# A change to a kernel

A Trainium2 kernel in raw Bass. Each change is traced through the code before it is run; then its result is given, and at the end why.

## The inputs

From the reference program:

~~~python
kernel_name = 'mk_adj_preln_d2_adj_r2_45198a'
_drawn_inputs = setup_inputs
def setup_inputs(seed: int=0):
    np.random.seed(seed)
    _w = jnp.asarray
    def _rec_inputs():
        import jax
        import jax.numpy as jnp
        _gk = jax.random.key(seed)
        x = -0.000929 + 1 * jax.random.normal(jax.random.fold_in(_gk, 1), (4096, 128), jnp.float32)
        _a = jax.random.bernoulli(jax.random.fold_in(_gk, 2), 0.000488281, (4096, 4096))
        _a = jnp.logical_or(_a, jnp.swapaxes(_a, -1, -2))
        _a = jnp.logical_or(_a, jnp.eye(4096, dtype=bool))
        adj = _a.astype(jnp.int32)
        return (x, adj)
    x, adj = _rec_inputs()
    def _L0_gnn_setup():
        import jax, jax.numpy as jnp
        import numpy as np
        from jax import lax
        N = 4096
        D = 128
        CHUNK = 128
        key = jax.random.key(seed)
        k1, k2 = jax.random.split(key)
        x = jax.random.normal(k1, (N, D), dtype=jnp.float32)
        adj = jax.random.randint(k2, (N, N), 0, 2, dtype=jnp.int32)
        return {'x': x, 'adj': adj}
    _L0_gnn_all = _L0_gnn_setup()
    _L0_gnn_in = {k: v for k, v in _L0_gnn_all.items() if k in ()}
    del _L0_gnn_all
    def _L1_gnn_setup():
        import jax, jax.numpy as jnp
        import numpy as np
        N = 6144
        IN_DIM = 128
        OUT_DIM = 128
        LR_SLOPE = 0.01
        NEG_INF = -9e+16
        key = jax.random.key(seed)
        k1, k2, k3, k4 = jax.random.split(key, 4)
        emb_mat = jax.random.normal(k1, (N, IN_DIM), dtype=jnp.float32)
        adj_mat = jax.random.randint(k2, (N, N), 0, 2, dtype=jnp.int32)
        W = jax.random.normal(k3, (OUT_DIM, IN_DIM), dtype=jnp.float32) * (2.0 / (IN_DIM + OUT_DIM)) ** 0.5
        a = jax.random.normal(k4, (2 * OUT_DIM, 1), dtype=jnp.float32) * (2.0 / (2 * OUT_DIM + 1)) ** 0.5
        return {'emb_mat': emb_mat, 'adj_mat': adj_mat, 'W': W, 'a': a}
    _L1_gnn_all = _L1_gnn_setup()
    _L1_gnn_in = {k: v for k, v in _L1_gnn_all.items() if k in ('W', 'a')}
    del _L1_gnn_all
    return {'x': x, 'adj': adj, 'L1_gnn_W': _L1_gnn_in['W'], 'L1_gnn_a': _L1_gnn_in['a']}
def setup_inputs(seed=0):
    import zlib
    import numpy as np
    out = dict(_drawn_inputs(seed))
    spreads = {}
    factors = {}
    for name, (base, spread) in spreads.items():
        noise = np.random.default_rng([zlib.crc32(name.encode()), seed]).standard_normal(out[name].shape)
        drawn = base * np.exp(spread * noise) if base else spread * noise
        out[name] = jnp.asarray(drawn.astype(out[name].dtype))
    for name, factor in factors.items():
        out[name] = (out[name] * factor).astype(out[name].dtype)
    return out
~~~

## The kernel

This version passes the check below. Parts that the changes do not touch are left out, as marked.

~~~python
import concourse.bass as bass
from concourse import mybir
from contextlib import ExitStack
import itertools
F32, I32 = mybir.dt.float32, mybir.dt.int32
BF16, F16 = mybir.dt.bfloat16, mybir.dt.float16
ALU = mybir.AluOpType
ACT = mybir.ActivationFunctionType
AX = mybir.AxisListType.X
P = 128
N = 4096
T = N // P
D = 128
HALF = N // 2
GROUPS = 256
BITS = N // GROUPS
LEVELS = 3
SLOTS = 16
BLOCKS = 5
EDGES = BLOCKS * P
SHARE = BLOCKS - 1
MOST = 4
GBLOCKS = SHARE * MOST + 1
E2 = EDGES + 2
ROWLEN = D + 2
WHOLE = SHARE * P
CHUNK = (WHOLE, WHOLE, P)
RING = 6
EW = D + 1
NEG_SLOPE = 0.01
EPS = 1e-5
HMAX = 64.0
BIG = 1e30
MASKED = -9e16
PAIRS = T // 2
OFF = 0.375
BASE = OFF * OFF
GROUPED = (1, 1, 2, 2, 2, 2, 2, 2, 1, 1)
GROUP_PAIRS = [list(range(sum(GROUPED[:g]), sum(GROUPED[:g + 1]))) for g in range(len(GROUPED))]
GROUP_OF = [g for g, n in enumerate(GROUPED) for _ in range(n)]
BACK = {2: [0], 3: [1], 15: [12], 16: [13], 17: [14], 18: [15], **{p + 3: [p] for p in range(2, 12)}}
EARLY = 2
SQ = 2
A0, A1, A2, A3, A4 = 1, 1, 0, 0, 1
B0, B1, B2, B3, B4 = 1, 1, 1, 1, 1
LAST = 22
DIAGW = GROUPS + T - 1
C_ID, C_ROW1, C_PB = 0, P, 2 * P
C_S = C_PB + BLOCKS * MOST
C_P1 = C_S + SLOTS
C_E0 = C_P1 + 1
C_BASE = C_E0 + 1
C_NARROW = C_BASE + MOST
NARROW = (("code_w", BITS * P), ("key_row", GROUPS), ("ones_b", P), ("diag_w", P), ("diag_c", DIAGW + 1),
          ("tri", P), ("iota_e", EDGES), ("shift_w", 2 * P), ("cut_w", 2 * P), ("ones_h", P))
CONSTS = C_NARROW + sum(n for _, n in NARROW) // 2
def constants():
    import numpy as np
    p = np.arange(P, dtype=np.float32)[:, None]
    c = np.zeros((P, C_NARROW), np.float32)
    c[:, C_ID:C_ID + P] = np.eye(P)
    c[:, C_ROW1:C_ROW1 + P] = np.arange(P)[None] + 1
    c[:, C_PB:C_PB + BLOCKS * MOST] = p + P * (np.arange(BLOCKS * MOST) % BLOCKS)[None]
    c[:, C_S:C_S + SLOTS] = np.arange(SLOTS)[None]
    c[:, C_P1:C_P1 + 1] = p + 1
    c[0, C_E0] = 1
    c[:, C_BASE:C_BASE + MOST] = SHARE * P * np.arange(MOST)[None]
    n = {name: np.zeros((P, width), np.float32) for name, width in NARROW}
    for k in range(BITS):
# ... lines 70 to 83 left out
    def bits(name):
        if name in ("code_w", "key_row", "ones_b", "diag_w", "diag_c"):
            return (n[name].view(np.uint32) >> 16).astype(np.uint16)
        return n[name].astype(np.float16).view(np.uint16)
    narrow = np.ascontiguousarray(np.concatenate([bits(name) for name, _ in NARROW], axis=1))
    return np.concatenate([c, narrow.view(np.float32)], axis=1)
class Chain:
    def __init__(self, eng, sem):
        self.eng, self.sem, self.n, self.seen = eng, sem, 0, 0
        eng.sem_inc(sem)
        eng.sem_clear(sem)
    def did(self, ins):
        ins.then_inc(self.sem, 1)
        self.n += 1
        return self.n
    def need(self, n):
        if self.seen < n:
            self.eng.wait_ge(self.sem, n)
            self.seen = n
    def then(self, ins):
        self.need(self.did(ins))
    def wait(self):
        self.need(self.n)
def build(nc, x, adj, W, a, consts, out, h_rows, e_rows):
    ctx = ExitStack()
    with ctx:
        def sb(name, shape, dt=F32):
            return ctx.enter_context(nc.sbuf_tensor(name, shape, dt))
        def ps(name, cols):
            return ctx.enter_context(nc.psum_tensor(name, [P, cols], F32))
        def sem(name):
            return ctx.enter_context(nc.semaphore(name))
# ... lines 116 to 122 left out
        def narrow(name, dt):
            at = C_NARROW + sum(itertools.takewhile(lambda n: n, (0 if m == name else n for m, n in NARROW))) // 2
            return cst[:, at:at + dict(NARROW)[name] // 2].bitcast(dt)
        code_w = narrow("code_w", BF16).rearrange("p (k r) -> p k r", k=BITS)
        key_row, ones_b, diag_w, diag_c = (narrow(name, BF16) for name in ("key_row", "ones_b", "diag_w", "diag_c"))
# ... lines 128 to 131 left out
        X = sb("X", [P, T, D])
        H = sb("H", [P, T, D])
        EN = sb("EN", [P, T, D + 2])
        G = sb("G", [P, 2, GBLOCKS, EW])
# ... lines 136 to 165 left out
        V = sb("V", [P, T, 20], F16)
        NV = sb("NV", [P, MOST, 20], F16)
# ... lines 168 to 175 left out
        S = sb("S", [P, 2, 2, BLOCKS, P])
# ... lines 177 to 180 left out
        WX = sb("WX", [P, D + 2])
# ... lines 182 to 201 left out
        O = sb("O", [P, 2, D])
# ... lines 203 to 213 left out
        aggT = h1T
        front_ps = ps("front_ps", 1024)
        key_ps = front_ps[:, 0:512]
        emb_ps = front_ps[:, 512:1024]
        list_ps = ps("list_ps", 512)
        gt_ps = ps("gt_ps", 1024)
        back_ps = ps("back_ps", 1024)
        seg_ps = ps("seg_ps", 512)
        LB = list_ps[:, 8:8 + 20 * BLOCKS * MOST].rearrange("p (b v) -> p b v", v=20)
        above_ps = list_ps[:, 8 + 20 * BLOCKS * MOST:8 + 20 * (BLOCKS + 1) * MOST].rearrange("p (u v) -> p u v", v=20)
# ... lines 224 to 253 left out
        def settled(eng, who):
            eng.sem_inc(passed[who])
# ... lines 256 to 262 left out
        gadj_in, gadj_used, gmax1_made, gprob_made = (sem(n) for n in ("gadj_in", "gadj_used", "gmax1_made", "gprob_made"))
        gt_ready, gprob_ready = sem("gt_ready"), sem("gprob_ready")
        gprobT_ps, gprobT_saved, gnum_made, gout_made, gout_stored = (sem(n) for n in ("gprobT_ps", "gprobT_saved", "gnum_made", "gout_made", "gout_stored"))
        block = ctx.enter_context(nc.Block())
        x_v = x.rearrange("(p t) d -> p t d", t=T)
        out_v = out.rearrange("(p t) d -> p t d", t=T)
        h_v = h_rows.rearrange("(p t) d -> p t d", t=T)
        e_v = e_rows.rearrange("(p t) d -> p t d", t=T)
        adj_v = adj.rearrange("(p t) n -> p t n", t=T)
        diag_v = adj.rearrange("r n -> (r n)")[0:N * N:N + 1].rearrange("(p t) -> p t", t=T)
        def wait(eng, s, value):
            if isinstance(value, int) and value <= 0:
                return
            eng.wait_ge(s, value)
        def span(g):
            return GROUP_PAIRS[g][0] * 2, len(GROUP_PAIRS[g]) * 2
        def closes(s):
            return next((g for g, pairs in enumerate(GROUP_PAIRS) if pairs[-1] == s), None)
        def back(s):
            return BACK.get(s, [])
        def turns(s, cuts, backs):
            if not cuts or not backs:
                return cuts + backs
            if closes(s) is None:
                return [cuts[0], backs[0], cuts[1], backs[1], backs[2], cuts[2]]
            return [cuts[0], cuts[1], backs[0], backs[1], backs[2], cuts[2]]
        order = []
        for s in range(LAST):
            first = [("cut", q * 3 + j) for q in BACK.get(s + 1, []) for j in range(3)]
            then = [("back", p * 3 + j) for p in BACK.get(s, []) for j in range(3)]
            order += turns(s, first, then)
        job = {what: n for n, what in enumerate(order)}
        def bank(kind, k):
            return back_ps[:, job[kind, k] % 2 * 512:(job[kind, k] % 2 + 1) * 512]
        def emptied(kind, k):
            kind, k = order[job[kind, k] - 2] if job[kind, k] >= 2 else ("cut", -1)
            return cut_saved if kind == "cut" else back_saved, k + 1
        def chunk(k):
            return k // 3, k % 3, CHUNK[k % 3]
        def place(t):
            g = GROUP_OF[t // 2]
            return g, t - span(g)[0]
        def rows(g, half):
            return G_last if half == 0 and g == len(GROUPED) - 1 else G[:, g % 2, :, :]
        def landed(g, b, half):
            use = lambda k, n: sum(1 for f in range(k) if f % 2 == g % 2 and b <= SHARE * span(f)[1])
            return 16 * (use(g + 1, 0) + (use(len(GROUPED), 0) if half else 0))
        def pair(buf, i, cols=slice(None)):
            return buf[:, bass.ds(i * 2, 2), cols] if len(buf.shape) == 3 else buf[:, bass.ds(i * 2, 2)]
        XC = 4
        TC = T // XC
        def flag(eng):
            eng.wait_ge(flag_made, 1)
            return eng.value_load(general[0:1, 0:1], min_val=0, max_val=1 << 20)
        def tile(buf, t, cols=slice(None)):
            return buf[:, bass.ds(t, 1), cols].rearrange("p a d -> p (a d)")
        @block.sync
        def _(sp):
            for c in range(XC):
                sp.dma_start(X[:, c * TC:(c + 1) * TC, :], x_v[:, c * TC:(c + 1) * TC, :]).then_inc(x_in[c], 16)
                if c == 0:
                    sp.dma_start(cst[:, :], consts).then_inc(cst_in, 16)
            sp.dma_start(Wsb[:, :], W).then_inc(w_in, 16)
            for h in range(2):
                sp.dma_start(asb[:, h:h + 1], a[h * P:(h + 1) * P, :]).then_inc(w_in, 16)
            def load_half(i, u, h):
                t = i * 2 + u
                wait(sp, signed, (t - 2) * 2 + h + 1)
                sp.dma_start(adj_in[:, u, h * HALF:(h + 1) * HALF],
                             tile(adj_v, t, slice(h * HALF, (h + 1) * HALF))).then_inc(adj_loaded[u][h], 16)
            def load(i):
                for u in range(2):
                    for h in range(2):
                        load_half(i, u, h)
            load(0)
            for c in range(XC):
                if c < XC // 2:
                    sp.wait_ge(h0_made, c + 1)
                else:
                    sp.wait_ge(h0_made2, c + 1 - XC // 2)
                sp.dma_start(h_v[:, c * TC:(c + 1) * TC, :], H[:, c * TC:(c + 1) * TC, :]).then_inc(h0_stored, 16)
                load_half(1, c // 2, c % 2)
            def step(s):
                if s + 2 < PAIRS:
                    load(s + 2)
                if s == PAIRS - 2:
                    with nc.allow_non_contiguous_dma(reason="diagonal"):
                        sp.dma_start(diag[:, :], diag_v).then_inc(diag_in, 16)
                for e in back(s - 3):
                    sp.wait_ge(emb_saved, e + 1)
                    sp.dma_start(pair(e_v, e), pair(EN, e)).then_inc(emb_stored[e % 2], 16)
            for s in range(LAST):
                step(s)
            for t in range(T):
                sp.wait_ge(out_made, t + 1)
                sp.dma_start(tile(out_v, t), O[:, t % 2, :]).then_inc(out_stored[t % 2], 16)
            for q in range(2):
                sp.wait_ge(out_stored[q], 16 * T // 2)
            with sp.If(flag(sp) > 0):
                sp.dma_start(X[:, :, :], x_v).then_inc(gx_in, 16)
                with sp.Fori(0, T) as t:
                    with sp.Fori(0, P // 2) as duo:
                        sp.wait_ge(grow_used, t * P + duo * 2 + 1)
                        for u in range(2):
                            sp.dma_start(row_in[:, u, :], adj[bass.ds(duo * 2 * T + u * T + t, 1), :].broadcast_to([P, N])).then_inc(grow_in[u], 16)
                with sp.Fori(0, T) as t:
                    sp.wait_ge(gadj_used, t + 1)
                    sp.dma_start(row_in[:, 0, :], tile(adj_v, t)).then_inc(gadj_in, 16)
                    sp.wait_ge(gout_made, t + 1)
                    sp.dma_start(tile(out_v, t), O[:, 0, :]).then_inc(gout_stored, 16)
                sp.wait_ge(gout_stored, 16 * T + 16)
        @block.gpsimd
        def _(pool):
            pool.wait_ge(h0_stored, 16 * XC)
            def gather(table, width, half, g, blocks):
                for b in blocks:
                    k = (b // SHARE) * BLOCKS + b % SHARE if b < SHARE * span(g)[1] else span(g)[1] * BLOCKS - 1
                    pool.indirect_dma_start(out=rows(g, half)[:, b, 0:width], out_offset=None, in_=table,
                                            in_offset=bass.IndirectOffsetOnAxis(ap=idx[:, g, k:k + 1], axis=0)).then_inc(gathered[g % 2][b], 16)
            def chunks(t):
                return t // 2 * 3 + (2 if t % 2 == 0 else 3)
            def fetch(table, width, half, g, freed):
                t0, n = span(g)
                for u in range(n):
                    if g >= 2:
                        old, m = span(g - 2)
                        last = min(u + (u == n - 1), m - 1)
                        pool.wait_ge(freed, old + last + 1 if half else chunks(old + last))
                    settled(pool, "pool")
                    gather(table, width, half, g, range(SHARE * u, SHARE * (u + 1) + (u == n - 1)))
# ... lines 393 to 397 left out
            for q in range(2):
                pool.wait_ge(emb_stored[q], 16 * PAIRS // 2)
            for g in range(len(GROUPED)):
                fetch(e_rows, EW, 1, g, num_made)
        @block.scalar
        def _(act):
            def square(i, u, h):
                t = i * 2 + u
                act.wait_ge(adj_loaded[u][h], i * 16 + 16)
                wait(act, keys_made, t - 3)
                act.activation(mask[:, i % 2, u, h * HALF:(h + 1) * HALF], adj_in[:, u, h * HALF:(h + 1) * HALF], ACT.Square,
                               bias=minus_off[:, :], accum_out=tile(deg, t, slice(h, h + 1))).then_inc(signed, 1)
            def inverse(c):
                ts = slice(c * TC, (c + 1) * TC)
                act.wait_ge(stats0, c + 1)
                act.activation(std[:, ts], mv[:, ts, 1], ACT.Sqrt, bias=eps[:, :]).then_inc(std0_made, 1)
# ... lines 414 to 426 left out
            for i in range(1, SQ):
                for u in range(2):
                    for h in range(2):
                        square(i, u, h)
            def save_scan(k):
                p, j, w = chunk(k)
                act.wait_ge(back_made, k + 1)
                wait(act, seg_made, p * 2 - (j == 0))
                act.activation(scanT[:, j, 0:w // P, :].rearrange("p b d -> p (b d)"), bank("back", k)[:, 0:w], ACT.Copy).then_inc(back_saved, 1)
            def save_cut(k):
                w = chunk(k)[2]
                act.wait_ge(cut_made, k + 1)
                wait(act, scanned, k - RING + 1)
                act.activation(cut[:, k % RING, 0:w], bank("cut", k)[:, 0:w], ACT.Copy).then_inc(cut_saved, 1)
            def normalise(r):
                act.wait_ge(x1_stats, r + 1)
                act.activation(pair(std, r), mv1[:, :, 1], ACT.Sqrt, bias=eps[:, :]).then_inc(std1_made, 1)
                wait(act, h1T_made, r)
                for u in range(2):
                    ins = act.activation(h1p[:, u, :], tile(X, r * 2 + u), ACT.Relu, bias=nmr[:, bass.ds(r * 2 + u, 1)])
                ins.then_inc(h1_made, 1)
            def save_turned(e):
                act.wait_ge(h1T_made, e + 1)
                act.activation(h1Tp[:, :, :].rearrange("p u d -> p (u d)"), emb_ps[:, 0:2 * P], ACT.Copy).then_inc(h1T_saved, 1)
            def save_emb(e):
                act.wait_ge(emb_made, e + 1)
                act.wait_ge(rstd1_made, e + 1)
                for u in range(2):
                    ins = act.activation(tile(EN, e * 2 + u), emb_ps[:, u * (D + 2):(u + 1) * (D + 2)], ACT.Copy,
                                         scale=rstd[:, bass.ds(e * 2 + u, 1)])
                ins.then_inc(emb_saved, 1)
            halves = ((i, u, h) for i in range(SQ, PAIRS) for u in range(2) for h in range(2))
            def squares(n):
                for i, u, h in itertools.islice(halves, n):
                    square(i, u, h)
            def step(s):
                ps, rs, es, qs = back(s), back(s - 1), back(s - 2), back(s + 1)
                squares(A0)
                for q in qs:
                    save_cut(q * 3)
                for e in es:
                    save_turned(e)
                squares(A1)
                for r in rs:
                    normalise(r)
                squares(A2)
                for p in ps:
                    save_scan(p * 3)
                for e in es:
                    save_emb(e)
                for q in qs:
                    save_cut(q * 3 + 1)
                squares(A3)
                for p in ps:
                    save_scan(p * 3 + 1)
                    save_scan(p * 3 + 2)
                for q in qs:
                    save_cut(q * 3 + 2)
                squares(A4)
            def close(s):
                ps, rs, es, qs = back(s), back(s - 1), back(s - 2), back(s + 1)
                squares(B0)
                for q in qs:
                    save_cut(q * 3)
                for e in es:
                    save_turned(e)
                squares(B1)
                for q in qs:
                    save_cut(q * 3 + 1)
                squares(B2)
                for r in rs:
                    normalise(r)
                for e in es:
                    save_emb(e)
                for p in ps:
                    save_scan(p * 3)
                squares(B3)
                for p in ps:
                    save_scan(p * 3 + 1)
                    save_scan(p * 3 + 2)
                for q in qs:
                    save_cut(q * 3 + 2)
                squares(B4)
            for s in range(LAST):
                if s < EARLY:
                    squares(4)
                    for q in back(s + 1):
                        for j in range(3):
                            save_cut(q * 3 + j)
                elif closes(s) is None:
                    step(s)
                else:
                    close(s)
            def mark_outside(t, u):
                if isinstance(t, int) and t >= T:
                    return
                wait(act, z_made, t - 1)
                act.activation(outside[:, u, :], iota_e[:, :], ACT.Square, bias=mid[:, bass.ds(t, 1)]).then_inc(c_out, 1)
                act.wait_ge(c_out, t + 1)
                act.activation(outside[:, u, :], outside[:, u, :], ACT.Relu, bias=reach[:, bass.ds(t, 1)], scale=BIG).then_inc(outside_made, 1)
            def tile1(t, u):
                if not isinstance(t, int) or t >= 1:
                    act.wait_ge(probT_made, t)
                    wait(act, num_made, t - 2)
                    act.activation(probT[:, 1 - u, :, :].rearrange("p b d -> p (b d)"), gt_ps[:, 0:EDGES], ACT.Copy).then_inc(probT_saved, 1)
                if not isinstance(t, int) or t < T:
                    act.wait_ge(m_made, t + 1)
                    wait(act, probs_made, t - 1)
                    act.activation(exp_pos[:, u, :], z[:, u, :], ACT.Exp, bias=bias[:, u, 0:1])
                    act.activation(exp_neg[:, u, :], z[:, u, :], ACT.Exp, bias=bias[:, u, 1:2], scale=NEG_SLOPE)
                    wait(act, out_made, t - 1)
                    act.activation(wself[:, u:u + 1], xself[:, bass.ds(t, 1)], ACT.Exp, bias=neg_max[:, u:u + 1]).then_inc(exps_made, 1)
                    mark_outside(t + 2, u)
# ... lines 540 to 556 left out
        def _(dve):
            def means(link, t):
                at = t % 4
                done = [link.did(dve.bn_stats(stat6[:, at + u, :], X[:, t + u, :])) for u in range(2)]
                for u in range(2):
                    link.need(done[u])
                    link.did(dve.bn_aggr(mv[:, t + u, :], stat6[:, at + u, :]))
            def scales(c):
                ts = slice(c * TC, (c + 1) * TC)
                dve.wait_ge(std0_made, c + 1)
                link.then(dve.reciprocal(rstd[:, ts], std[:, ts]))
                link.did(dve.scalar_tensor_tensor(nmr[:, ts], mv[:, ts, 0], -1.0, rstd[:, ts], ALU.mult, ALU.mult))
                link.wait()
                dve.sem_inc(scales0)
            def relu_norm(c):
                for t in range(c * TC, (c + 1) * TC):
                    link.did(dve.tensor_scalar(H[:, t, :], X[:, t, :], rstd[:, t:t + 1], nmr[:, t:t + 1], ALU.mult, ALU.add))
                link.wait()
                piece = H[:, c * TC:(c + 1) * TC, :].rearrange("p t d -> p (t d)")
                dve.tensor_scalar(piece, piece, 0.0, None, ALU.max).then_inc(h0_made2, 1)
# ... lines 577 to 587 left out
            scales(XC - 1)
            def scan_max(k):
                p, j, w = chunk(k)
                last = scan[:, (k - 1) % 2, CHUNK[j - 1] - 1:CHUNK[j - 1]] if j else 0.0
                dve.wait_ge(gt_made, k + 1)
                dve.wait_ge(cut_saved, k + 1)
                wait(dve, back_made, k - 1)
                if j:
                    dve.wait_ge(scanned, k)
                dve.tensor_tensor_scan(scan[:, k % 2, 0:w], cut[:, k % RING, 0:w], gt_ps[:, k % 2 * 512:k % 2 * 512 + w], last, ALU.add, ALU.max).then_inc(scanned, 1)
            def row_ends(p, u, part):
                lo, hi = ((0, 3), (3, BLOCKS))[part]
                last = last_row[:, bass.ds(p * 2 + u, 1), lo:hi].rearrange("p a b -> p b a").broadcast_to([P, hi - lo, P])
                dve.wait_ge(lists_taken, GROUP_OF[p] + 1)
                wait(dve, seg_made, (p - 1) * 2)
                dve.tensor_tensor(S[:, p % 2, u, lo:hi, :], row1.rearrange("p (a r) -> p a r", a=1).broadcast_to([P, hi - lo, P]),
                                  last, ALU.is_equal).then_inc(ends_made, 1)
            def inverse_std(i):
                dve.wait_ge(std1_made, i + 1)
                dve.reciprocal(pair(rstd, i), pair(std, i)).then_inc(rstd1_made, 1)
            def residual(r):
                dve.wait_ge(seg_made, r * 2 + 2)
                dve.tensor_tensor(agg[:, :, :], seg2, pair(H, r), ALU.max).then_inc(seg_taken, 1)
                yield
                wait(dve, std1_made, r)
                dve.wait_ge(seg_taken, r + 1)
                link = Chain(dve, c_seg)
                link.did(dve.tensor_tensor(pair(X, r), pair(X, r), agg[:, :, :], ALU.add))
                yield
                link.wait()
                for u in range(2):
                    link.did(dve.bn_stats(stat6[:, u, :], tile(X, r * 2 + u)))
                    yield
                for u in range(2):
                    link.need(2 + u)
                    link.did(dve.bn_aggr(mv1[:, u, :], stat6[:, u, :]))
                    yield
                link.wait()
                dve.tensor_scalar(pair(nmr, r), mv1[:, :, 0], -1.0, None, ALU.mult).then_inc(x1_stats, 1)
                yield
            def read_keys(s):
                ps, es = back(s), back(s - 2)
                more = itertools.chain(*(residual(r) for r in back(s - 1)))
                go = lambda: next(more, None)
                g = closes(s)
                if s < PAIRS:
                    at = (s - GROUP_PAIRS[GROUP_OF[s]][0]) * 2
                    dve.wait_ge(keys_made, s * 2 + 2)
# ... lines 636 to 645 left out
                    m = link.did(dve.max(top[:, at + 1, 8:16], keys2[:, 1, :]))
                if g is None:
                    for p in ps:
                        scan_max(p * 3)
                if g is not None:
                    t0, n = span(g)
                    w = n * SLOTS
# ... lines 653 to 685 left out
                    for u in range(n):
                        link.need(m[u])
                        m[u] = link.did(dve.max(val[:, u, 8:16], cand2[:, u, :]))
                    go()
                    link.wait()
                    link.did(dve.tensor_scalar(valid[:, 0:n, :], val[:, 0:n, :], 0.0, None, ALU.is_gt))
                    go()
                    link.wait()
                    link.did(dve.scalar_tensor_tensor(V[:, take, 0:SLOTS], val[:, 0:n, :], -float(N // 2 + 1), valid[:, 0:n, :], ALU.add, ALU.mult))
                    with nc.allow_low_precision(reason="a count up to 16"):
                        link.did(dve.tensor_reduce(V[:, take, 18], valid[:, 0:n, :], AX, ALU.add))
                    link.wait()
                    dve.sem_inc(counted)
                for _ in more:
                    pass
                for e in es:
                    inverse_std(e)
                for p in ps:
                    if g is None:
                        scan_max(p * 3 + 1)
                        scan_max(p * 3 + 2)
                    else:
                        scan_max(p * 3)
            def spans(g):
                t0, n = span(g)
                take = slice(t0, t0 + n)
                dve.wait_ge(start_made, g + 1)
                wait(dve, cut_made, (t0 + n - 2 * MOST) // 2 * 3)
                link = Chain(dve, c_span)
                a = link.did(dve.tensor_tensor_scan(begin[:, 1:n], list_ps[:, 4:4 + n - 1], base[:, 1:n], 0.0, ALU.add, ALU.max))
                link.did(dve.tensor_copy(NV[:, 0:n, 0:19], above_ps[:, 0:n, 0:19]))
                link.need(a)
                a = link.did(dve.tensor_tensor(carry[:, 0:n], begin[:, 0:n], base[:, 0:n], ALU.subtract))
                link.need(a)
                b = link.did(dve.tensor_tensor(start[:, take], list_ps[:, 0:n], carry[:, 0:n], ALU.add))
                link.did(dve.scalar_tensor_tensor(V[:, take, 16], carry[:, 0:n], first_row, list_ps[:, 0:n], ALU.mult, ALU.add))
                link.need(b)
                for u in range(n):
                    ins = dve.tensor_scalar(ge_s[:, (t0 + u) % (2 * MOST), 2:E2], iota_e[:, :], start[:, t0 + u:t0 + u + 1], None, ALU.is_ge)
                    if u < n - 1:
                        link.did(ins)
                link.wait()
                ins.then_inc(spans_made, 1)
            def lists(s):
                g = closes(s)
                ends = iter([(p, u, part) for p in back(s + 1)[:1] for u in range(2) for part in range(2)])
                def fill():
                    for p, u, part in itertools.islice(ends, 1):
                        row_ends(p, u, part)
                if g is not None:
                    for p in back(s):
                        scan_max(p * 3 + 1)
                        scan_max(p * 3 + 2)
                    t0, n = span(g)
                    dve.wait_ge(lists_made, g + 1)
# ... lines 741 to 757 left out
                    fill()
                    link.wait()
                    shared = red_all[:, t0 + 1:t0 + n, 0]
                    link.did(dve.tensor_tensor(shared, shared, red_all[:, t0:t0 + n - 1, SHARE], ALU.add))
                    link.wait()
                    dve.tensor_scalar(idx[:, g, at], flat(red_all), float(N // 2), float(N - 1), ALU.add, ALU.min).then_inc(idx_ready, 1)
                for p, u, part in ends:
                    row_ends(p, u, part)
            relu_norm(2)
            relu_norm(3)
            dve.memset(ge_s[:, :, 0:2], 0.0)
            dve.memset(ones[:, :], 1.0)
            dve.memset(begin[:, :], 0.0)
            dve.memset(V[:, :, 16:20], 0.0).then_inc(cst_made, 1)
            dve.wait_ge(cst_in, 16)
            dve.wait_ge(cst_made, 1)
            dve.tensor_copy(V[:, :, 17], cst[:, C_P1:C_P1 + 1].broadcast_to([P, T])).then_inc(cst_made, 1)
            dve.wait_ge(cst_made, 2)
            def step(s):
                for p in back(s)[1:]:
                    for u in range(2):
                        for part in range(2):
                            row_ends(p, u, part)
                read_keys(s)
                if closes(s) is not None:
                    spans(closes(s))
                lists(s)
            for s in range(LAST):
                step(s)
            link = Chain(dve, c_set)
            dve.wait_ge(signed, 2 * T)
            dve.wait_ge(diag_in, 16)
            link.then(dve.tensor_copy(cnt[:, :], V[:, :, 18]))
            link.then(dve.tensor_tensor(end[:, :], start[:, :], cnt[:, :], ALU.add))
            link.then(dve.tensor_tensor(mid[:, :], start[:, :], end[:, :], ALU.add))
            link.then(dve.tensor_tensor(reach[:, :], cnt[:, :], cnt[:, :], ALU.mult))
            link.did(dve.tensor_scalar(mid[:, :], mid[:, :], -0.5, 0.5, ALU.mult, ALU.add))
            link.then(dve.tensor_scalar(reach[:, :], reach[:, :], -0.25 * BIG, None, ALU.mult))
            dve.sem_inc(spans_kept)
            link.then(dve.tensor_tensor(bad[:, 0, :], deg[:, :, 0], deg[:, :, 1], ALU.add))
            link.then(dve.scalar_tensor_tensor(bad[:, 0, :], cnt[:, :], -0.25, bad[:, 0, :], ALU.mult, ALU.add))
            link.then(dve.tensor_scalar(bad[:, 0, :], bad[:, 0, :], -(N * BASE + 0.25), None, ALU.add))
            link.then(dve.tensor_tensor(bad[:, 0, :], bad[:, 0, :], bad[:, 0, :], ALU.mult))
            link.did(dve.tensor_scalar(bad[:, 0, :], bad[:, 0, :], 0.01, None, ALU.is_ge))
            link.did(dve.tensor_scalar(bad[:, 1, :], cnt[:, :], float(SLOTS), None, ALU.is_ge))
            link.did(dve.tensor_scalar(bad[:, 2, :], rest[:, :], float(GROUPS), None, ALU.is_ge))
            link.did(dve.tensor_scalar(bad[:, 3, :], end[:, :], float(EDGES), None, ALU.is_gt))
            link.then(dve.tensor_scalar(bad[:, 4, :], diag[:, :], 1.0, None, ALU.not_equal))
            dve.tensor_reduce(bad_row[:, :], bad[:, :, :].rearrange("p c t -> p (c t)"), AX, ALU.add).then_inc(checked, 1)
            dve.wait_ge(emb_saved, PAIRS)
            tgt, src = EN[:, :, D], EN[:, :, D + 1]
            link = Chain(dve, c_set)
# ... lines 810 to 930 left out
        def _(pe):
# ... lines 932 to 935 left out
            pe.matmul(emb_ps[:, D + 1:D + 2], Wsb[:, :], asb[:, 0:1], start=True, stop=True).then_inc(wx_ps_made, 1)
            def codes(i, u):
                pe.wait_ge(signed, i * 4 + u * 2 + 2)
                if u == 0:
                    wait(pe, keys_taken, i)
                keys = key_ps[:, u * GROUPS:(u + 1) * GROUPS]
                pe.matmul(keys, ones_b[:, :], key_row[:, :], start=True, stop=False)
                for k in range(BITS):
                    pe.matmul(keys, code_w[:, k, :], mask[:, i % 2, u, k * GROUPS:(k + 1) * GROUPS], start=False, stop=False)
                first = T - 1 - (i * 2 + u)
                pe.matmul(keys, diag_w[:, :], diag_c[:, first:first + GROUPS], start=False, stop=True).then_inc(keys_made, 1)
            codes(0, 0)
            codes(0, 1)
            def turn_gathered(k):
                p, j, w = chunk(k)
                g, v = place(p * 2)
                wait(pe, scanned, k - 1)
                for b in range(w // P):
                    at = v * SHARE + j * SHARE + b
                    pe.wait_ge(gathered[g % 2][at], landed(g, at, 0))
                    ins = pe.transpose(gt_ps[:, k % 2 * 512 + b * P:k % 2 * 512 + (b + 1) * P], rows(g, 0)[:, at, 0:D], ident)
                ins.then_inc(gt_made, 1)
            def turn_back(k):
                w = chunk(k)[2]
                pe.wait_ge(scanned, k + 1)
                wait(pe, *emptied("back", k))
                for b in range(w // P):
                    ins = pe.transpose(bank("back", k)[:, b * P:(b + 1) * P], scan[:, k % 2, b * P:(b + 1) * P], ident)
                ins.then_inc(back_made, 1)
            def pick_ends(p, u):
                pe.wait_ge(back_saved, p * 3 + u + 2)
                pe.wait_ge(ends_made, p * 4 + u * 2 + 2)
                if u == 0:
                    wait(pe, seg_taken, p)
                for b in range(BLOCKS):
                    ins = pe.matmul(seg_ps[:, u * D:(u + 1) * D], S[:, p % 2, u, b, :], scanT[:, u + b // SHARE, b % SHARE, :], start=(b == 0), stop=(b == BLOCKS - 1))
                ins.then_inc(seg_made, 1)
            def cuts(k):
                p, j, w = chunk(k)
                pe.wait_ge(spans_made, GROUP_OF[p] + 1)
                wait(pe, *emptied("cut", k))
                parts = [(p * 2 + j, 0, w)] * (j < 2) + [(p * 2 + j - 1, WHOLE, P)] * (j > 0)
                for t, lo, n in parts:
                    for i in range(2):
                        ins = pe.matmul(bank("cut", k)[:, 0:n], cut_w[:, i, :], ge_s[:, t % (2 * MOST), lo + 2 - i:lo + 2 - i + n],
                                        start=(t, i) == (parts[0][0], 0), stop=(t, i) == (parts[-1][0], 1))
                ins.then_inc(cut_made, 1)
            def turn_h1(e):
                pe.wait_ge(h1_made, e + 1)
                if e == 0:
                    pe.wait_ge(wx_saved, 1)
                wait(pe, emb_saved, e)
                for u in range(2):
                    ins = pe.transpose(emb_ps[:, u * P:(u + 1) * P], h1p[:, u, :], ident)
                ins.then_inc(h1T_made, 1)
            def embed(e):
                pe.wait_ge(h1T_saved, e + 1)
                for u in range(2):
                    ins = pe.matmul(emb_ps[:, u * (D + 2):(u + 1) * (D + 2)], h1Tp[:, u, :], WX[:, :], start=True, stop=True)
                ins.then_inc(emb_made, 1)
            def starts(g):
                t0, n = span(g)
                pe.wait_ge(counted, g + 1)
                wait(pe, lists_taken, g)
                cnt_h = V[:, t0:t0 + n, 18]
                pe.matmul(list_ps[:, 0:n], tri[:, :], cnt_h, start=True, stop=True)
                pe.matmul(list_ps[:, 4:4 + n], ones_h[:, :], cnt_h, start=True, stop=True)
                pe.matmul(above_ps[:, 0:n, :], shift_w[:, 0, :], V[:, t0:t0 + n, :], start=True, stop=True)
                pe.matmul(above_ps[:, 0:n, 16], shift_w[:, 1, :], cnt_h, start=True, stop=True).then_inc(start_made, 1)
            def fill_lists(g):
                t0, n = span(g)
                pe.wait_ge(spans_made, g + 1)
                for u in range(n):
                    for b in range(BLOCKS):
                        at = 8 + 20 * (u * BLOCKS + b)
                        edges = slice(2 + b * P, 2 + (b + 1) * P)
                        pe.matmul(list_ps[:, at:at + 19], ge_s[:, (t0 + u) % (2 * MOST), edges], V[:, t0 + u, 0:19], start=True, stop=False)
                        ins = pe.matmul(list_ps[:, at:at + 19], ge_s[:, (t0 + u) % (2 * MOST), edges], NV[:, u, 0:19], start=False, stop=True)
                ins.then_inc(lists_made, 1)
            def ahead(s):
                for q in back(s + 1):
                    turn_gathered(q * 3)
                    turn_gathered(q * 3 + 1)
            def picks(s):
                for p in back(s - 1):
                    pick_ends(p, 0)
                    pick_ends(p, 1)
            def step(s):
                ps, es, qs = back(s), back(s - 2), back(s + 1)
                more = s + 1 < PAIRS
                for q in qs:
                    cuts(q * 3)
                picks(s)
                for e in es:
                    turn_h1(e)
                if more:
                    codes(s + 1, 0)
                for p in ps:
                    turn_back(p * 3)
                    turn_gathered(p * 3 + 2)
                if more:
                    codes(s + 1, 1)
                for q in qs:
                    cuts(q * 3 + 1)
                for e in es:
                    embed(e)
                for p in ps:
                    turn_back(p * 3 + 1)
                    turn_back(p * 3 + 2)
                for q in qs:
                    cuts(q * 3 + 2)
                if closes(s + 1) is None:
                    ahead(s)
            def close(s, g):
                ps, es, qs = back(s), back(s - 2), back(s + 1)
                more = s + 1 < PAIRS
                if s >= EARLY:
                    for q in qs:
                        cuts(q * 3)
                    picks(s)
                    for e in es:
                        turn_h1(e)
                    if more:
                        codes(s + 1, 0)
                        codes(s + 1, 1)
                    for e in es:
                        embed(e)
                    ahead(s - 1)
                    for q in qs:
                        cuts(q * 3 + 1)
                starts(g)
                for p in ps:
                    turn_back(p * 3)
                    turn_gathered(p * 3 + 2)
                fill_lists(g)
                if s < EARLY:
                    codes(s + 1, 0)
                    codes(s + 1, 1)
                    for q in qs:
                        cuts(q * 3)
                        cuts(q * 3 + 1)
                for p in ps:
                    turn_back(p * 3 + 1)
                    turn_back(p * 3 + 2)
                for q in qs:
                    cuts(q * 3 + 2)
                if closes(s + 1) is None:
                    ahead(s)
            for s in range(LAST):
                if closes(s) is None:
                    step(s)
                else:
                    close(s, closes(s))
            pe.wait_ge(checked, 1)
            pe.matmul(list_ps[:, 0:1], ones[:, :], bad_row[:, :], start=True, stop=True).then_inc(bad_summed, 1)
            def targets(t):
                g, v = place(t)
                wait(pe, z_made, t - 1)
                for b in range(BLOCKS):
                    pe.wait_ge(gathered[g % 2][v * SHARE + b], landed(g, v * SHARE + b, 1))
                    ins = pe.matmul(tb_ps[t % 2][:, b * P:(b + 1) * P], rows(g, 1)[:, v * SHARE + b, D:D + 1].broadcast_to([P, P]), ident, start=True, stop=True)
                ins.then_inc(tb_made, 1)
            def turn_prob(t, u):
                pe.wait_ge(probs_made, t + 1)
                wait(pe, probT_saved, t)
                for b in range(BLOCKS):
                    ins = pe.transpose(gt_ps[:, b * P:(b + 1) * P], prob[:, u, b * P:(b + 1) * P], ident)
                ins.then_inc(probT_made, 1)
            def product(t):
                g, v = place(t)
                pe.wait_ge(probT_saved, t + 1)
                wait(pe, num_taken, t)
                for b in range(BLOCKS):
                    ins = pe.matmul(seg_ps[:, 0:D], probT[:, t % 2, b, :], rows(g, 1)[:, v * SHARE + b, 0:D], start=(b == 0), stop=(b == BLOCKS - 1))
                ins.then_inc(num_made, 1)
# ... lines 1111 to 1135 left out
                    def product(j, first, last):
                        pe.wait_ge(gprob_ready, t * T + j + 1)
                        pe.transpose(emb_ps[:, 0:P], h1, ident).then_inc(gprobT_ps, 1)
                        pe.wait_ge(gprobT_saved, t * T + j + 1)
                        ins = pe.matmul(seg_ps[:, 0:D], h1T, tile(EN, j, slice(0, D)), start=first, stop=last)
                        if last:
                            ins.then_inc(gnum_made, 1)
# ... lines 1143 to 1146 left out
def kernel(**inputs):
# ... lines 1148 to 1155 left out
    for name, value in given.items():
        a = _np.ascontiguousarray(value)
        arrays[f"in_{name}_dram"] = a
        args.append(nc.dram_tensor(f"in_{name}_dram", a.shape, _mybir.dt.from_np(a.dtype), kind="ExternalInput").ap())
    args.append(nc.dram_tensor("out_0_dram", (N, D), _mybir.dt.float32, kind="ExternalOutput").ap())
    args.append(nc.dram_tensor("h_rows", (N, D), _mybir.dt.float32, kind="Internal").ap())
    args.append(nc.dram_tensor("e_rows", (N, ROWLEN), _mybir.dt.float32, kind="Internal").ap())
    build(nc, *args)
    r = _run(nc, [arrays], core_ids=[0])
    return r.results[0]["out_0_dram"]
~~~

## The check

Each version is built for the chip and then run in the instruction-level simulator with its race detector on. The run must end, and the outputs must be finite and agree with the reference within bounds. A version can fail by a data race, a semaphore race, a deadlock, NaN or inf, wrong values, a read of memory that it has not written, or a refusal by the build. The simulator fills memory that was never written with NaN and refuses most reads of bytes that still belong to an earlier tile.

## Change 1, to the kernel above

~~~diff
--- before.py
+++ after.py
@@ -43,7 +43,7 @@
 SQ = 2
 A0, A1, A2, A3, A4 = 1, 1, 0, 0, 1
 B0, B1, B2, B3, B4 = 1, 1, 1, 1, 1
-LAST = 22
+LAST = 20
 DIAGW = GROUPS + T - 1
 C_ID, C_ROW1, C_PB = 0, P, 2 * P
 C_S = C_PB + BLOCKS * MOST
@@ -283,6 +283,8 @@
         def turns(s, cuts, backs):
             if not cuts or not backs:
                 return cuts + backs
+            if s >= PAIRS:
+                return backs + cuts
             if closes(s) is None:
                 return [cuts[0], backs[0], cuts[1], backs[1], backs[2], cuts[2]]
             return [cuts[0], cuts[1], backs[0], backs[1], backs[2], cuts[2]]
@@ -342,13 +344,17 @@
                     sp.wait_ge(h0_made2, c + 1 - XC // 2)
                 sp.dma_start(h_v[:, c * TC:(c + 1) * TC, :], H[:, c * TC:(c + 1) * TC, :]).then_inc(h0_stored, 16)
                 load_half(1, c // 2, c % 2)
+            def saved(s):
+                if s < PAIRS:
+                    return back(s - 3)
+                return back(s - 1) if s > PAIRS else back(s - 3) + back(s - 2) + back(s - 1)
             def step(s):
                 if s + 2 < PAIRS:
                     load(s + 2)
                 if s == PAIRS - 2:
                     with nc.allow_non_contiguous_dma(reason="diagonal"):
                         sp.dma_start(diag[:, :], diag_v).then_inc(diag_in, 16)
-                for e in back(s - 3):
+                for e in saved(s):
                     sp.wait_ge(emb_saved, e + 1)
                     sp.dma_start(pair(e_v, e), pair(EN, e)).then_inc(emb_stored[e % 2], 16)
             for s in range(LAST):
@@ -483,6 +489,24 @@
                 for q in qs:
                     save_cut(q * 3 + 2)
                 squares(A4)
+            def drain(s):
+                if s == PAIRS:
+                    for r in back(s - 1):
+                        normalise(r)
+                    for e in back(s - 2):
+                        save_turned(e)
+                        save_emb(e)
+                for p in back(s):
+                    for j in range(3):
+                        save_scan(p * 3 + j)
+                for e in back(s - 1):
+                    save_turned(e)
+                    save_emb(e)
+                for q in back(s + 1):
+                    for j in range(3):
+                        save_cut(q * 3 + j)
+                for p in back(s):
+                    normalise(p)
             def close(s):
                 ps, rs, es, qs = back(s), back(s - 1), back(s - 2), back(s + 1)
                 squares(B0)
@@ -509,10 +533,13 @@
                 squares(B4)
             for s in range(LAST):
                 if s < EARLY:
-                    squares(4)
                     for q in back(s + 1):
                         for j in range(3):
+                            squares(1)
                             save_cut(q * 3 + j)
+                    squares(1 if back(s + 1) else 4)
+                elif s >= PAIRS:
+                    drain(s)
                 elif closes(s) is None:
                     step(s)
                 else:
@@ -706,6 +733,25 @@
                         scan_max(p * 3 + 2)
                     else:
                         scan_max(p * 3)
+            def drain(s):
+                if s == PAIRS:
+                    for e in back(s - 2):
+                        inverse_std(e)
+                    for r in back(s - 1):
+                        for _ in residual(r):
+                            pass
+                for p in back(s):
+                    for j in range(3):
+                        scan_max(p * 3 + j)
+                for e in back(s - 1):
+                    inverse_std(e)
+                for p in back(s):
+                    for q in back(s + 1):
+                        for u in range(2):
+                            for part in range(2):
+                                row_ends(q, u, part)
+                    for _ in residual(p):
+                        pass
             def spans(g):
                 t0, n = span(g)
                 take = slice(t0, t0 + n)
@@ -778,6 +824,9 @@
                     for u in range(2):
                         for part in range(2):
                             row_ends(p, u, part)
+                if s >= PAIRS:
+                    drain(s)
+                    return
                 read_keys(s)
                 if closes(s) is not None:
                     spans(closes(s))
@@ -1020,21 +1069,44 @@
                 for p in back(s - 1):
                     pick_ends(p, 0)
                     pick_ends(p, 1)
+            def drain(s):
+                ps, qs = back(s), back(s + 1)
+                if s == PAIRS:
+                    picks(s)
+                    for e in back(s - 2):
+                        turn_h1(e)
+                        embed(e)
+                for p in ps:
+                    if s > PAIRS:
+                        turn_gathered(p * 3)
+                        turn_gathered(p * 3 + 1)
+                    turn_back(p * 3)
+                    turn_gathered(p * 3 + 2)
+                    turn_back(p * 3 + 1)
+                    turn_back(p * 3 + 2)
+                for e in back(s - 1):
+                    turn_h1(e)
+                for p in ps:
+                    pick_ends(p, 0)
+                for e in back(s - 1):
+                    embed(e)
+                for p in ps:
+                    pick_ends(p, 1)
+                for q in qs:
+                    for j in range(3):
+                        cuts(q * 3 + j)
             def step(s):
                 ps, es, qs = back(s), back(s - 2), back(s + 1)
-                more = s + 1 < PAIRS
                 for q in qs:
                     cuts(q * 3)
                 picks(s)
                 for e in es:
                     turn_h1(e)
-                if more:
-                    codes(s + 1, 0)
+                codes(s + 1, 0)
                 for p in ps:
                     turn_back(p * 3)
                     turn_gathered(p * 3 + 2)
-                if more:
-                    codes(s + 1, 1)
+                codes(s + 1, 1)
                 for q in qs:
                     cuts(q * 3 + 1)
                 for e in es:
@@ -1069,10 +1141,11 @@
                     turn_gathered(p * 3 + 2)
                 fill_lists(g)
                 if s < EARLY:
+                    for q in qs:
+                        cuts(q * 3)
                     codes(s + 1, 0)
                     codes(s + 1, 1)
                     for q in qs:
-                        cuts(q * 3)
                         cuts(q * 3 + 1)
                 for p in ps:
                     turn_back(p * 3 + 1)
@@ -1082,7 +1155,9 @@
                 if closes(s + 1) is None:
                     ahead(s)
             for s in range(LAST):
-                if closes(s) is None:
+                if s >= PAIRS:
+                    drain(s)
+                elif closes(s) is None:
                     step(s)
                 else:
                     close(s, closes(s))
~~~

### Trace

1. Hunks in order.
- `LAST` 22 → 20.
- `turns` gives `backs + cuts` for s >= 16, which alters the `back_ps` parity map.
- Sync: `saved(s)` moves the `e_rows` stores (`emb_saved`, `emb_stored`).
- Scalar: new `drain`; the EARLY steps interleave `squares(1)` with `save_cut`; s >= 16 is dispatched to `drain`.
- Vector: new `drain` replaces `read_keys`/`lists` for s >= 16.
- Tensor: new `drain`; `step` loses `more`; the early `close` moves `cuts(q*3)` ahead of the two `codes`.

2. Schedule facts. `BACK` gives 2:[0], 3:[1], 5:[2], …, 14:[11], 15:[12], 16:[13], 17:[14], 18:[15]. Steps 4 and 19 are empty. Groups close at 0, 1, 3, 5, 7, 9, 11, 13, 14, 15. `step` therefore runs at s = 2, 4, …, 12 only, where s+1 < 16, so dropping `more` changes nothing. `close` keeps it, so no codes(16) is issued at 15.

3. Are all squares issued? `halves` holds 14*4 = 56. Steps 0 and 1 take 4 each, then six step/close pairs (2,3)…(12,13) take 3+5 each: 8+48 = 56. The drain needs none. In step 1 the new loop takes 1+1+1, then `squares(1 if back(s + 1) else 4)` takes 1: four. In step 0 `back(1)` is empty, so four.

4. Can the early interleave deadlock? Scalar at s=1: square t=6 h0, save_cut(0), t=6 h1, save_cut(1), t=7 h0, save_cut(2), t=7 h1, once the loop is read in its own order (square before each cut: t6h0, cut0, t6h1, cut1, t7h0, cut2, t7h1). The squares need keys_made >= 3 or 4, given by codes(1,·) in close(0). The loads of pair 3 need signed >= 9..12, and 12 is reached in step 0. Save_cut(0) needs cut_made >= 1; TensorE issues cuts(0) after fill_lists(1), which waits for spans_made 2 from the Vector engine's spans(1). Save_cut(1) needs cuts(1), behind codes(2,0) and codes(2,1), which need signed 10 and 12 (already 12) and keys_taken 2 from `read_keys(1)`. Cuts(2) needs cut_saved >= 1. No cycle.

5. Does the moved cuts(0) read ready data? `pe.wait_ge(spans_made, GROUP_OF[p] + 1)` is 1, from spans(0). Job order at s=1 is c0, c1, c2, with c2 sharing c0's bank and waiting for its save. Codes write `key_ps`, another bank.

6. Bank map of the tail. s=15: c39 c40 b36 b37 b38 c41. s=16: b39 b40 b41 c42 c43 c44. s=17: b42 b43 b44 c45 c46 c47. s=18: b45 b46 b47. TensorE issues exactly this order: turn_backs first, cuts last. Waits: b39 on back_saved 39, b40 on cut_saved 42, b41 on back_saved 40, c42 on 41, c43 on 42, c44 on cut_saved 43, b42 on cut_saved 44, b43 on 45, b44 on back_saved 43. Each names the previous tenant of the bank, so no `back_ps` conflict.

7. TensorE at 16. `ahead(15)` has issued turn_gathered(39) and (40), so skipping them when s == PAIRS is right. Picks(12) need back_saved 38 and 39 (close 15 saves 36..38), ends_made 50 and 52 (row_ends(12) in lists(14)), and seg_taken 12 (residual(11) in read_keys(15)). turn_h1(11) needs h1_made 12 and emb_saved 11, both from Scalar step 15. embed(11) needs h1T_saved 12.

8. Scalar at 16 puts normalise(12) before save_turned(11). Is that circular with embed(11)? normalise(12) needs x1_stats 13, from Vector's residual(12), which needs seg_made 26; TensorE issued those picks before turn_h1(11). It also needs h1T_made 12, which turn_h1(11) gives before embed(11) blocks. Vector's inverse_std(11) needs std1_made 12 from normalise(11). Closed.

9. Rest of 16. scan(39): gt_made 40, cut_saved 40 from close(15). turn_gathered(41) needs scanned 40; scan(41) needs back_made 40; turn_back(41) needs scanned 42. Save_scan(39) needs seg_made 25, the others 26. Then turn_h1(12): h1_made 13, emb_saved 12. pick_ends(13,0): back_saved 41, ends_made 54 (row_ends(13) in lists(15)), seg_taken 13. embed(12): Scalar saves the turn after scan 41. pick_ends(13,1): back_saved 42. Save_emb(12) needs rstd1_made 13, from inverse_std(12), which Vector issues before residual(13) waits on seg_made 28. Cuts 42..44 and save_cut 42..44 alternate; save_cut(44) needs scanned 39. normalise(13) follows and gets x1_stats 14.

10. Step 17. turn_gathered(42) needs scanned 41, (43) needs 42, (44) needs 43. Row_ends(14), issued in Vector drain 16, gives ends_made 58; its lists_taken 9 was reached at 14. Row_ends(15) runs at 17 with lists_taken 10 and seg_made 28, freeing S[1]. Cuts(45) needs spans_made 10. The cycle is that of step 16.

11. Steps 18 and 19. 18: scans 45..47, turn_h1(14), picks(15), residual(15), normalise(15). `back(19)` is empty, so no row_ends or cuts. 19: turn_h1(15), embed(15), save_turned(15), save_emb(15), inverse_std(15). All 16 pairs complete with LAST = 20.

12. Same-engine hazard on `scan`: scan(41) reads the end of scan[0], and scan(42) writes scan[0] without a `scanned` wait. Between them residual(13) waits for seg_made 28, reached through back_saved 42 and turn_back(41), hence scanned 42. For 38 → 39 residual(12) plays that role through seg_made 26.

13. Single buffers. `mv1`: residual(r) waits std1_made r. `h1p`: normalise(r) waits h1T_made r. `scanT`: j=0 is read only by pick u=0, matching seg_made 2p-1. `seg_ps`: pick u=0 waits seg_taken. `emb_ps`: turn_h1 waits emb_saved e, embed waits h1T_saved. `c_seg`: `Chain` clears it after `link.wait()` has covered every counted increment; the last instruction increments x1_stats instead.

14. Stores. `saved`: s=5..15 stores 0..9, s=16 stores 10, 11, 12, then 13, 14, 15. Each parity gets 8, matching `16 * PAIRS // 2`. Sync has no `load` calls left after 13 and issues the diagonal's load at 14, so blocking at 16 holds nobody. Pool's group 9 needs chunk count 42, i.e. turn_gathered(41) in drain 16, before turn_gathered(45).

15. Left-out lines (the other `lists`, `read_keys` and buffer declarations) are not judged. Forecast: pass. The riskiest access is the reordered `back_ps` use in the tail, closed by `wait(pe, *emptied("back", k))` over a job order equal to the issue order; the next is normalise(12) ahead of save_turned(11), closed by picks(16) and turn_h1(11) preceding embed(11).

Verdict before the run: it passes the check (chance of passing: 92 in 100).

### Result

The version passed the check. It also gave the right result on a Trainium2 chip.

## Why change 1 passed

A near version deadlocked:

~~~text
DeadlockException: Deadlock detected!
simulate(): machine quiescent with 12 timeline(s) still parked — deadlock:
  Core 0: ACT waits for DVE, DVE waits for ACT.
  The program has branches, so an instruction said to be still to come may never run.
  Core 0: ACT is stuck at I-1927 (Activation, kernel.py:457): rstd1_made (Sem166) is 12 and must be >= 13. DVE I-4265 (Reciprocal, kernel.py:630) would add 1, but DVE is stuck at it; 2 more instructions would add to it.
[cut]
~~~

From that version to this one:

~~~diff
--- before.py
+++ after.py
@@ -345,4 +345,8 @@
                 sp.dma_start(h_v[:, c * TC:(c + 1) * TC, :], H[:, c * TC:(c + 1) * TC, :]).then_inc(h0_stored, 16)
                 load_half(1, c // 2, c % 2)
+            def saved(s):
+                if s < PAIRS:
+                    return back(s - 3)
+                return back(s - 1) if s > PAIRS else back(s - 3) + back(s - 2) + back(s - 1)
             def step(s):
                 if s + 2 < PAIRS:
@@ -351,5 +355,5 @@
                     with nc.allow_non_contiguous_dma(reason="diagonal"):
                         sp.dma_start(diag[:, :], diag_v).then_inc(diag_in, 16)
-                for e in back(s - 3) if s < PAIRS + 1 else back(s - 2) + (back(s - 3) if s == PAIRS + 1 else []):
+                for e in saved(s):
                     sp.wait_ge(emb_saved, e + 1)
                     sp.dma_start(pair(e_v, e), pair(EN, e)).then_inc(emb_stored[e % 2], 16)
@@ -731,11 +735,16 @@
                         scan_max(p * 3)
             def drain(s):
-                for r in back(s - 1) if s == PAIRS else []:
-                    for _ in residual(r):
-                        pass
-                    inverse_std(r)
+                if s == PAIRS:
+                    for e in back(s - 2):
+                        inverse_std(e)
+                    for r in back(s - 1):
+                        for _ in residual(r):
+                            pass
                 for p in back(s):
                     for j in range(3):
                         scan_max(p * 3 + j)
+                for e in back(s - 1):
+                    inverse_std(e)
+                for p in back(s):
                     for q in back(s + 1):
                         for u in range(2):
@@ -744,5 +753,4 @@
                     for _ in residual(p):
                         pass
-                    inverse_std(p)
             def spans(g):
                 t0, n = span(g)
@@ -1064,5 +1072,4 @@
             def drain(s):
                 ps, qs = back(s), back(s + 1)
-                es = back(s - 2) + (back(s - 1) if s == PAIRS + 1 else [])
                 if s == PAIRS:
                     picks(s)
~~~

The weakest place is the hand-over at s = 16. `read_keys(15)` has run inverse_std only up to pair 10, since back(13) = [10], so the new Vector `drain` must supply pair 11 itself. `for e in back(s - 2): inverse_std(e)` does, bringing `rstd1_made` to 12. `for e in back(s - 1): inverse_std(e)` then gives 13 before residual(13), so save_emb(12) passes its wait and Scalar reaches normalise(13).

The near version had no call for pair 11. It ran residual(12) and `inverse_std(r)` with r = 12, so the counter was 11 + 1 = 12, as the message says. save_emb(11) would pass on that wrong increment, while save_emb(12) waits for 13. Vector's next Reciprocal is inverse_std(13), placed after residual(13). It waits for `std1_made` 14 from normalise(13), which Scalar issues behind save_emb(12). Those instances are inferred; the message prints the counter, a Reciprocal, and "2 more instructions", which fits pairs 14 and 15.

The rule comes from the code: `act.wait_ge(rstd1_made, e + 1)` needs one inverse_std per pair, in pair order, and each engine runs its queue in program order. Restoring pair 11 while keeping the old position was not run; by the counts it would also give 13 in time.

The trace in hindsight. The forecast was right. Steps 8 and 9 decided it: inverse_std(11) is accounted for at s = 16, and inverse_std(12) comes before residual(13), which gives `rstd1_made` 13. Step 14 is false at "Pool's group 9 needs chunk count 42, i.e. turn_gathered(41)": span(7) starts at tile 24, the last wait is chunks(26) = 13*3 + 2 = 41, given by turn_gathered(40) in ahead(15). That step also rested on Pool's first-half calls, which are left out. Step 8 is right that `std1_made` 12 comes from normalise(11): normalise(11), in Scalar step 15, gives 12, and normalise(12) gives 13. Had inverse_std(11) needed normalise(12), the order would be circular, because Vector issues it before residual(12), which normalise(12) waits for. The result settles the doubts about the tail's `back_ps` order, the early interleave and normalise(12) before save_turned(11).

To carry over. When the tail of a software pipeline is moved into a new drain routine, list for each counted call the last pair the old loop handled and the first the drain handles; a skipped pair leaves the counter one short, and a later pair's increment can meet the skipped pair's wait.
